# A change to a kernel

A Trainium2 kernel in raw Bass for eight cores. Each change is traced through the code before it is run; then its result is given, and at the end why.

## The inputs

The reference program's inputs, by name, type and shape, before any split over the cores:

~~~text
x: float32 [32, 64, 128]
ctx_1024: float32 [32, 1601, 128]
L0_xattn_Wq: float32 [128, 128]
L0_xattn_bq: float32 [128]
L0_xattn_Wk: float32 [128, 128]
L0_xattn_bk: float32 [128]
L0_xattn_Wv: float32 [128, 128]
L0_xattn_bv: float32 [128]
L0_xattn_Wo: float32 [128, 128]
L0_attn_w_qkv: float32 [128, 384]
L0_attn_b_qkv: float32 [384]
L0_attn_a_q: float32 [8, 16]
L0_attn_b_q: float32 [16, 8]
L0_attn_a_v: float32 [8, 16]
L0_attn_b_v: float32 [16, 8]
L0_attn_w_proj: float32 [128, 128]
L0_attn_b_proj: float32 [128]
L0_ffn_gate_w: float32 [8, 128]
L0_ffn_w1: float32 [8, 512, 128]
L0_ffn_w2: float32 [8, 128, 512]
L0_ffn_w3: float32 [8, 512, 128]
~~~

## The kernel

This version passes the check below. Parts that the changes do not touch are left out, as marked.

~~~python
from contextlib import ExitStack
import concourse.bass as bass
from concourse import mybir
import numpy as np
F32 = mybir.dt.float32
BF16 = mybir.dt.bfloat16
U32 = mybir.dt.uint32
I32 = mybir.dt.int32
ALU = mybir.AluOpType
ACT = mybir.ActivationFunctionType
AX = mybir.AxisListType
CORES = 8
B_ALL, N, C = 32, 64, 128
B = B_ALL // CORES
M = 1601
H, D = 16, 8
T = B * N
TILES = T // 128
PAIRS = H // 2
GROUPS = 2
GP = PAIRS // GROUPS
MT = -(-M // 128)
MPAD = MT * 128
# ... lines 24 to 27 left out
SLOT_STEP = 8
CELL = 64
MAX_ROWS = [6, 7, 14]
CUTS = [(0, 402), (402, 400), (802, 400), (1202, 399)]
NCUT = len(CUTS)
UC = GP * NCUT
# ... lines 34 to 61 stand in the diff
HT = HID // 128
EPS = 1e-5
ROOT_BITS = float(0x5f3759df)
ROOT_STEPS = 3
ROOT_OPS = 2 + 3 * ROOT_STEPS - 1
SCALE = float(D) ** -0.5
# ... lines 68 to 75 stand in the diff
STAGES = ["turn", "q", "k", "v", "s0", "s1", "w0", "w1", "values", "project", "turn again", "gate"]
STAGE = {name: n for n, name in enumerate(STAGES)}
A_FROM = GROUPS * (B // TILES) + 1
# ... lines 79 to 91 left out
BASE = [("WqT0", 128), ("WkT0", 128), ("bq0", 1), ("bk0", 1), ("block_heads", 2)]
# ... lines 93 to 97 left out
    return sum(w for _, w in pack)
def column(pack, name):
    at = 0
# ... lines 101 to 104 left out
INS = {
    "x": (T, C), "ctxT": (B, C, M), "first": (128, width(FIRST)), "base": (128, width(BASE)),
    "cross": (128, width(CROSS)),
    "self": (128, width(SELF)), "lora": (R, width(LORAS)),
    "W1T": (C, EXPERTS, HID), "W3T": (C, EXPERTS, HID), "W2T": (128, EXPERTS, HT, C),
}
def neighbour(b, g, k):
# ... lines 112 to 121 stand in the diff
    u = GROUPS * b + g
    chunks = [(u + 1, n) for n in range(ahead(u + 1), UC)] + [(u + 2, n) for n in range(ahead(u + 2))]
# ... lines 124 to 130 stand in the diff
        for g in range(GROUPS):
            order += [c for c in s1_chunks(b, g) if c]
    return order
S1_NUMBER = {c: n for n, c in enumerate(s1_order())}
def s1_bank(n):
    banks = FIRST_BANKS if n < UC else S1_BANKS
    return banks[n % len(banks)]
def s1_before(n):
    return max((i + 1 for i in range(n) if s1_bank(i) == s1_bank(n)), default=0)
def values_at():
    at, kept = {}, []
    for pair in range(MT * GROUPS * B // 2):
# ... lines 143 to 149 left out
def uses():
    out = [("m", 0, 0)]
    for b in range(B):
        for g in range(GROUPS):
            for s in range(MT):
                if (c := k_at(b, g, s)) is not None:
                    out.append(("k", b + 2, c))
                if g == 1 and s in V_AT and b + 1 < B:
# ... lines 158 to 164 stand in the diff
                out += [("a", 0, STAGE[n]) for n in SHARED if STAGE_AT[n] == MT * (GROUPS * b + g - A_FROM) + s]
# ... lines 166 to 175 stand in the diff
        return where.enter_context(nc.sbuf_tensor(name, shape, dt))
    def sem(name):
        return ctx.enter_context(nc.semaphore(name))
    def wait(eng, s, v):
        if v > 0:
            eng.wait_ge(s, v)
    def unit(b, g):
        return GROUPS * b + g
    def there(b, g=0):
        return 0 <= b < B
# ... lines 186 to 188 left out
        for name, at in STAGE_AT.items():
# ... lines 190 to 200 left out
    with ctx:
        x_all = sb("x_all", [128, TILES, C])
        first = sb("first_sb", [128, width(FIRST)])
        base = sb("base_sb", [128, width(BASE)])
# ... lines 205 to 209 left out
        def of_first(n):
            return first[:, column(FIRST, n)]
# ... lines 212 to 217 left out
        def of_base(n):
            return base[:, column(BASE, n)]
# ... lines 220 to 233 left out
        xnT = sb("xnT", [128, T])
        bo = sb("bo", [128, C])
        mxc = sb("mxc", [128, 2, GP, NCUT])
# ... lines 237 to 242 left out
        lwq = sb("lwq", [128, HG, BLOCKS, 32])
# ... lines 244 to 249 left out
        V2 = sb("V2", [128, B, PAIRS, 32])
# ... lines 251 to 264 left out
        Kpart = sb("Kpart", [128, 2, 3, M], BF16, where=early)
        Krest = sb("Krest", [128, NCUT, CUTS[0][1]], where=early)
        Qst = sb("Qst", [128, PAIRS, T], BF16, where=early)
        Kst = sb("Kst", [128, 2, PAIRS, MPAD], BF16, where=early)
        V = sb("V", [128, 2, MT, PAIRS, 32], where=early)
# ... lines 270 to 284 left out
        ps = ctx.enter_context(nc.psum_tensor("ps", [128, 8, 512], F32))
        psS2 = ps[:, 3:6, :]
        psO = ps[:, 6, :]
        psM = ps[:, 7, :]
        def k_bank(b, c):
            return psM if b >= 2 else ps[:, front_bank("k", b, c), :]
        def v_bank(b, c):
# ... lines 292 to 307 stand in the diff
        made = sem("made")
        warm_made = sem("warm_made")
        qst_made = sem("qst_made")
        nmp_made = sem("nmp_made")
        pads = sem("pads")
        ln_stat = sem("ln_stat")
# ... lines 314 to 316 left out
        ln_ev = sem("ln_ev")
        proj = sem("proj")
# ... lines 319 to 324 left out
        q0_proj = sem("q0_proj")
        q0_ev = sem("q0_ev")
        kmid_done = sem("kmid_done")
        kf_done = sem("kf_done")
        khi1_done = sem("khi1_done")
# ... lines 330 to 332 left out
        krest2_done = sem("krest2_done")
        kmid2_done = sem("kmid2_done")
        klo_done = sem("klo_done")
        bank_full = sem("bank_full")
        v_done = sem("v_done")
        s1_done = sem("s1_done")
        max_done = sem("max_done")
# ... lines 340 to 391 left out
        def inverse_deviations(eng, n):
            k = (n - 1) // 2
            y, x, t = (a[:, k:k + 1] for a in (rstd, var_eps, newton))
            done = ROOT_OPS * (n - 1)
            for step in range(ROOT_STEPS):
                eng.wait_ge(root, done + 3 * step + 2)
                eng.tensor_scalar(t, y, y, x, ALU.mult, ALU.mult).then_inc(root, 1)
                eng.wait_ge(root, done + 3 * step + 3)
                eng.tensor_scalar(t, t, -0.5, 1.5, ALU.mult, ALU.add).then_inc(root, 1)
                eng.wait_ge(root, done + 3 * step + 4)
                eng.tensor_tensor(y, y, t, ALU.mult).then_inc(root if step < ROOT_STEPS - 1 else ln_stat, 1)
            eng.wait_ge(ln_stat, 4 * n + 3)
        block = ctx.enter_context(nc.Block())
        @block.sync
        def _(sp):
# ... lines 407 to 419 stand in the diff
                for s in range(SLOTS):
                    sp.dma_start(Qst[s::SLOT_STEP, :, :], qparts[:, Q_PART[s], :]).then_inc(qall_in, 16)
            def k_slots(b, g, parts=(0, 1, 2)):
                for s in range(SLOTS):
                    if K_PART[s] in parts:
                        sp.dma_start(Kst[s::SLOT_STEP, b % 2, GP * g:GP * g + GP, 0:M],
                                     Kpart[group_rows(g), b % 2, K_PART[s], :]).then_inc(kst_in[b % 2][g], 16)
            def k_stack(b):
                sp.wait_ge(klo_done, NCUT * (b + 1))
# ... lines 429 to 438 stand in the diff
            k_slots(0, 0, (2,))
# ... lines 440 to 445 stand in the diff
            sp.wait_ge(klo_done, 2 * NCUT)
            k_slots(1, 0, (2,))
            k_slots(1, 1)
            sp.dma_start(selfw[:], t["self"]).then_inc(self_in, 16)
            sp.dma_start(lora[:], t["lora"]).then_inc(self_in, 16)
            sp.wait_ge(bank_full, 1 + USE["v", 0, NV - 1])
            sp.dma_start(ctx_of[3], t["ctxT"][3]).then_inc(ctx_in[3], 16)
            k_stack(2)
            sp.wait_ge(s2_done, pairs_with(0))
            sp.dma_start(W3T[:], t["W3T"]).then_inc(ffn_in, 16)
            k_stack(3)
            sp.wait_ge(bank_full, 1 + USE["v", 2, NV - 1])
            sp.dma_start(W1T[:], t["W1T"]).then_inc(ffn_in, 16)
            sp.wait_ge(bank_full, 1 + USE["v", B - 1, NV - 1])
            for done in kst_in[0]:
                sp.wait_ge(done, 2 * 16 * SLOTS)
            sp.dma_start(W2T[:], t["W2T"]).then_inc(ffn_in, 16)
            for k in range(TILES):
                sp.wait_ge(y_done, 1 + max(j for j, (e, tiles) in enumerate(JOBS) if k in tiles))
                sp.dma_start(out[128 * k:128 * k + 128], x_all[:, k, :]).then_inc(o_out, 16)
            sp.wait_ge(o_out, 16 * TILES)
        @block.gpsimd
# ... lines 468 to 491 stand in the diff
            def k_high(b, c):
                at, w = CUTS[c]
                n = NCUT * (b - 2) + c
                if c == 0:
                    for done in kst_in[b % 2]:
                        pool.wait_ge(done, 16 * SLOTS)
                pool.wait_ge(kf_done, NCUT * (b - 1) + c + 1)
                high, rest = Kpart[:, b % 2, 0, at:at + w], rest_of(b, c)
                nc.gpsimd.tensor_copy(high, rest).then_inc(khi2_done, 1)
# ... lines 501 to 506 stand in the diff
                pool.wait_ge(den_done, 3 * u + 3)
                nc.gpsimd.tensor_tensor(On[:, g, :], O[:, g, :], den[:, g, :], ALU.mult).then_inc(norm_done, 1)
                pool.wait_ge(norm_done, u + 1)
# ... lines 510 to 520 left out
            def k_rest(b, c):
                at, w = CUTS[c]
                pool.wait_ge(khi1_done, NCUT * b + c + 1)
                rest = rest_of(b, c)
# ... lines 525 to 530 stand in the diff
            k_rest(1, 0)
            for c in range(1, NCUT):
# ... lines 533 to 539 stand in the diff
                p = P2[:, n % 2, :].rearrange("p (a k) -> p a k", k=N)
                nc.gpsimd.tensor_tensor(p, p, den2[:, n % 2, :].unsqueeze(2).broadcast_to((128, 8, N)), ALU.mult)\
                  .then_inc(c_norm, 1)
# ... lines 543 to 553 stand in the diff
                if b == B - 1:
                    for n in range(2):
                        weights(n)
                divide(b, 0)
            divide(B - 1, 1)
# ... lines 559 to 563 left out
        def _(pe):
            mm = nc.tensor.matmul
            def turn_tiles(n, bank):
                pe.wait_ge(ln_stat, 4 * n + 4)
# ... lines 568 to 571 left out
            def bank(kind, b, c):
# ... lines 573 to 579 left out
                if last == "l":
                    read, count = ((lora_ev, 1), (wq2_done, 1), (lora_ev, 7), (lora_ev, 8))[cc]
                    pe.wait_ge(read, count)
# ... lines 583 to 586 left out
            def bank_in_front(kind, b, c):
                before = IN_RING.index((kind, b, c)) - 4
                if before >= 0:
                    last, bb, cc = IN_RING[before]
                    pe.wait_ge({("k", 0): krest0_done, ("k0", 0): k0_done, ("k", 1): kf_done}[last, bb], cc + 1)
# ... lines 592 to 599 stand in the diff
                at, w = CUTS[c]
                if b >= 2:
                    bank("k", b, c)
                else:
                    bank_in_front("k", b, c)
                if b and c == 0:
                    pe.wait_ge(ctx_in[b], 16)
                if b == 0 and c % HC == 0:
                    pe.wait_ge(ctx0_in[c // HC], 16)
                mm(k_bank(b, c)[:, 0:w], of_first("WkT"), ctx_of[b][:, at:at + w], start=True, stop=True)\
                    .then_inc(bank_full, 1)
            def v_chunk(b, c):
                if b:
                    bank("v", b, c)
                    pe.wait_ge(ctx_in[b], 16)
                else:
                    bank_in_front("v", 0, c)
                    if c == 0:
                        pe.wait_ge(cross_in, 16)
                for m in range(VT * c, min(VT * c + VT, MT)):
                    w = 128 if m < MT - 1 else LAST_ROWS
                    last = mm(v_bank(b, c)[0:w, 128 * (m - VT * c):128 * (m - VT * c) + 128],
                              ctx_of[b][:, 128 * m:128 * m + w], of_cross("WvT"), start=True, stop=True)
                last.then_inc(bank_full, 1)
            def first_s1(c):
                at, w = CUTS[c]
                for j in range(GP):
                    number = S1_NUMBER[0, 0, GP * c + j]
                    if j == 0:
                        pe.wait_ge(k0_done, c + 1)
                    if number == 0:
                        pe.wait_ge(q0_done, 1)
                    if number == FIRST_BANKS.index(7):
                        pe.wait_ge(proj_ev, 1)
                    wait(pe, max_done, s1_before(number))
                    block = slice(32 * j, 32 * j + 32)
                    mm(ps[:, s1_bank(number), 0:w], Q0[block, :], K0[block, at:at + w], start=True, stop=True)\
                        .then_inc(s1_done, 1)
            def s1(b, g, n):
                j, c = chunk_of(n)
                at, w = CUTS[c]
# ... lines 641 to 654 stand in the diff
                pe.wait_ge(nm_chain, 5 * unit(b, g) + 5)
                for j in range(GP):
                    swapped = j % 2 if b or g else 0
                    for h in range(2):
                        of = CELL * (h ^ swapped)
                        last = mm(psM[CELL * h:CELL * h + CELL, N * j:N * j + N], nmp[:, g, j, :], identb[:, of:of + CELL],
                                  start=True, stop=True)
# ... lines 662 to 675 stand in the diff
                                rows, at = CELL * h, GP * N * half + N * j
                                last = mm(psS2[k:k + KEYS, (2 * pair + h) % S2_BANKS, at:at + N],
                                          Kst[rows:rows + CELL, b % 2, GP * g + j, 128 * m + k:128 * m + k + KEYS],
                                          Qst[rows:rows + CELL, GP * g + j, N * b:N * b + N], start=True, stop=True)
                last.then_inc(s2_done, 1)
            def av(n):
                b, g, m = tile_of(n)
                if m == 0:
                    pe.wait_ge(v_done, NV * (b + 1))
                    pe.wait_ge(pads, FILLS.index(("V0", "V1")[b % 2]) + 1)
                    wait(pe, o_read, unit(b, g))
# ... lines 687 to 693 left out
            def project_out(b):
                bank("y", b, 0)
                pe.wait_ge(norm_done, unit(b, 1) + 1)
                r = N * (b % 2)
                for g in range(GROUPS):
                    for h in range(2):
                        last = mm(psM[r:r + N, 0:C], On[:, g, N * h:N * h + N], WoP[:, g, h, :],
                                  start=(g == 0 and h == 0), stop=(g == 1 and h == 1))
                last.then_inc(bank_full, 1)
            pe.wait_ge(warm_made, 1)
            for n in range(WARM):
# ... lines 705 to 731 stand in the diff
                    mm(psM[:, 0:128], of_cross("bv"), of_cross("WoT"), start=True, stop=True)
                    pe.wait_ge(self_in, 16 * 2)
                    mm(psM[:, 128:256], of_lora("aqT"), of_lora("bbq"), start=True, stop=True)
                    last = mm(psM[:, 256:384], of_lora("avT"), of_lora("bbv"), start=True, stop=True)
                if part == 1:
                    pe.wait_ge(lora_ev, 4)
                    last = mm(psM, of_self("wqT"), lwq[:].rearrange("p a b c -> p (a b c)"), start=True, stop=True)
# ... lines 739 to 744 left out
                if part == 3:
                    pe.wait_ge(lora_ev, 7)
                    last = mm(psM[:, 0:128], bv2[:], of_self("Wp"), start=True, stop=True)
                last.then_inc(bank_full, 1)
            def step(b, g):
                nxt = neighbour(b, g, 1)
                todo = s1_chunks(b, g)
                for m in range(MT):
# ... lines 753 to 762 stand in the diff
                    if g == 1 and m in V_AT and b + 1 < B:
                        v_chunk(b + 1, V_AT[m])
                    for tile in AV_AT.get(n, ()):
# ... lines 766 to 772 stand in the diff
                    if name := stage_at(late(b, g, m)):
                        stage(0, name)
            def stage(k, name):
                if k == 0 and name in SHARED:
                    bank("a", 0, STAGE[name])
                elif k == 0:
                    before = [n for n in STAGES[:STAGE[name]] if OWN_BANK.get(n) == OWN_BANK[name]]
                    pe.wait_ge(*(a_read(0, before[-1]) if before else (max_done, len(S1_NUMBER))))
                elif STAGE[name] < 2:
                    pe.wait_ge(max_done, len(S1_NUMBER))
                    pe.wait_ge(x1_done, B)
                else:
                    pe.wait_ge(*a_read(k, STAGES[STAGE[name] - 2]))
                to = a_bank(k, name)
# ... lines 787 to 789 left out
                elif name in ("q", "k"):
                    pe.wait_ge(ln_ev, 2 * k + 2)
                    w, done = (Wq2[:], q2_pe) if name == "q" else (of_self("wk"), k2_pe)
# ... lines 793 to 795 left out
                    last.then_inc(done, 1)
                elif name == "v":
                    pe.wait_ge(ln_ev, 2 * k + 2)
# ... lines 799 to 919 left out
        def _(act):
# ... lines 921 to 926 left out
            def evacuate(n, bank):
                act.wait_ge(ln_tr, n + 1)
                nc.scalar.activation(xnT[:, norm_columns(n)], bank[:, 0:128 * len(norm_tiles(n))], ACT.Copy)\
                  .then_inc(ln_ev, 1)
            def first_k_in(c):
                at, w = CUTS[c]
                act.wait_ge(bank_full, USE["k0", 0, c] + 1)
                nc.scalar.activation(K0[:, at:at + w], ps[:, front_bank("k0", 0, c), 0:w], ACT.Identity,
                                     bias=of_base("bk0")).then_inc(k0_done, 1)
            def k_in(b, c):
                at, w = CUTS[c]
                act.wait_ge(bank_full, USE["k", b, c] + 1)
                if b == 0:
                    nc.scalar.activation(Kpart[:, 0, 0, at:at + w], k_bank(0, c)[:, 0:w], ACT.Identity, bias=of_first("bk"))\
                      .then_inc(khi1_done, 1)
                    return
                if b > 1:
                    act.wait_ge(klo_done, NCUT * (b - 1) + c + 1)
                nc.scalar.activation(rest_of(b, c), k_bank(b, c)[:, 0:w], ACT.Identity, bias=of_first("bk"))\
                  .then_inc(kf_done, 1)
            def k_high(c):
                at, w = CUTS[c]
                act.wait_ge(kf_done, c + 1)
                nc.scalar.activation(Kpart[:, 1, 0, at:at + w], rest_of(1, c), ACT.Copy).then_inc(khi1_done, 1)
            def k_middle(b, c):
                at, w = CUTS[c]
                act.wait_ge(krest1_done if b else krest0_done, c + 1)
                nc.scalar.activation(Kpart[:, b, 1, at:at + w], rest_of(b, c), ACT.Copy).then_inc(kmid_done, 1)
            def v_in(b, c):
                n = min(VT, MT - VT * c)
                w = 128 if c < NV - 1 else LAST_ROWS
                act.wait_ge(bank_full, USE["v", b, c] + 1)
                if b >= 2 and c == 0:
                    act.wait_ge(av_done, MT * unit(b - 1, 0))
                nc.scalar.activation(V[0:w, b % 2, VT * c:VT * c + n, :, 0:16],
                                     v_bank(b, c)[0:w, 0:128 * n].rearrange("p (m a k) -> p m a k", a=PAIRS, k=16),
                                     ACT.Copy).then_inc(v_done, 1)
            def exp(n):
                act.wait_ge(s2_done, n // 2 + 1)
                wait(act, av_done, n // 2 * 2 + 2 - P_SLOTS)
                nc.scalar.activation(P[:, n % P_SLOTS, :], psS2[:, n % S2_BANKS, :], ACT.Exp).then_inc(exp_done, 1)
            def read_out(b, g):
                u = unit(b, g)
                act.wait_ge(av_done, MT * u + MT)
                wait(act, norm_done, u - 1)
                nc.scalar.activation(O[:, g, :], psO[:, 0:128], ACT.Copy).then_inc(o_read, 1)
            act.wait_ge(made, 1)
# ... lines 974 to 994 stand in the diff
                    last = nc.scalar.activation(K2[:, a, :], a_bank(k, "k")[:, 128 * a:128 * a + 128], ACT.Identity,
                                                bias=of_self("sbk")[:, a:a + 1])
                last.then_inc(k2_done, 1)
            def read(k, name):
                bank = a_bank(k, name)
                if name == "turn":
                    evacuate(2 * k + 1, bank)
# ... lines 1002 to 1009 left out
                elif name in ("w0", "w1") and k:
                    half = int(name == "w1")
                    act.wait_ge(c_tr, 2 * k + half + 1)
                    nc.scalar.activation(P2T[:, half, :], bank, ACT.Copy).then_inc(c_trv, 1)
# ... lines 1014 to 1022 left out
            for b in range(B):
                for g in range(GROUPS):
                    for m in range(MT):
                        prev, nxt = neighbour(b, g, -1), neighbour(b, g, 1)
# ... lines 1027 to 1046 left out
            def gate(n):
                act.wait_ge(h_pe, 2 * n + 1)
                wait(act, h_done, n - 1)
                nc.scalar.activation(sil[:, n % 2, :], ps[:, 1 + n % 2, :], ACT.Tanh, scale=0.5).then_inc(h_sil, 1)
# ... lines 1051 to 1076 left out
                gate(n)
        @block.vector
        def _(dve):
            v = nc.vector
# ... lines 1081 to 1087 stand in the diff
                    dve.wait_ge(*((x1_done, 2 * k + 2) if n % 2 else (x2_done, k + 1)))
                for m in norm_tiles(n):
                    last = v.bn_stats(stats[:, m, :], x_all[:, m, :])
                last.then_inc(ln_stat, 1)
                dve.wait_ge(ln_stat, 4 * n + 1)
                for m in norm_tiles(n):
                    last = v.bn_aggr(mv[:, m, :], stats[:, m, :])
                last.then_inc(ln_stat, 1)
                if n:
                    y, x = rstd[:, k:k + 1], var_eps[:, k:k + 1]
                    done = ROOT_OPS * (n - 1)
                    dve.wait_ge(ln_stat, 4 * n + 2)
                    v.tensor_scalar(x, mv[:, k, 1:2], EPS, None, ALU.add).then_inc(root, 1)
                    dve.wait_ge(root, done + 1)
                    v.tensor_scalar(y.bitcast(I32), x.bitcast(I32), -0.5, ROOT_BITS, ALU.mult, ALU.add).then_inc(root, 1)
            def norm_rows(n):
                if n == 0:
                    dve.wait_ge(ln_std, 1)
                    v.reciprocal(rstd[:], std[:]).then_inc(ln_stat, 1)
                dve.wait_ge(ln_stat, 4 * n + 3)
# ... lines 1108 to 1110 left out
                last.then_inc(ln_stat, 1)
# ... lines 1112 to 1115 left out
            def queries():
                dve.wait_ge(proj, 1)
                v.tensor_scalar(qf[:], psM[:, 0:T], of_first("bq"), SCALE, ALU.add, ALU.mult).then_inc(proj_ev, 1)
            def first_queries():
                dve.wait_ge(q0_proj, 1)
                v.tensor_scalar(q0f, ps[:, 0, T:T + N], of_base("bq0"), SCALE, ALU.add, ALU.mult).then_inc(q0_ev, 1)
                dve.wait_ge(q0_ev, 1)
                v.tensor_tensor(Q0.rearrange("p (h q) -> p h q", h=2), q0f.unsqueeze(1).broadcast_to((128, 2, N)),
                                of_base("block_heads").unsqueeze(2).broadcast_to((128, 2, N)), ALU.mult).then_inc(q0_done, 1)
            def k_rest(c):
                at, w = CUTS[c]
# ... lines 1127 to 1136 stand in the diff
                q = Qst[:, GP * g:GP * g + GP, N * b:N * b + N]
                v.tensor_tensor(q, psM[:, 0:GP * N].rearrange("p (j q) -> p j q", j=GP), q, ALU.add).then_inc(max_rows, 1)
            def chunk_max(b, g, n):
                j, c = chunk_of(n)
                number = S1_NUMBER[b, g, n]
# ... lines 1142 to 1147 stand in the diff
                v.tensor_reduce(nmf[:, g, :], mxc[:, g, :, :], AX.X, ALU.max, negate=True).then_inc(nm_chain, 1)
                dve.wait_ge(nm_chain, 5 * u + 1)
                dve.wait_ge(nmp_made, 1)
                v.tensor_copy(nmp[:, g, :, MAX_ROWS[0]], nmf[:, g, :]).then_inc(nm_chain, 1)
                dve.wait_ge(nm_chain, 5 * u + 2)
                v.tensor_tensor(nmf[:, g, :], nmf[:, g, :], nmp[:, g, :, MAX_ROWS[0]], ALU.subtract).then_inc(nm_chain, 1)
                dve.wait_ge(nm_chain, 5 * u + 3)
                v.tensor_copy(nmp[:, g, :, MAX_ROWS[1]], nmf[:, g, :]).then_inc(nm_chain, 1)
                dve.wait_ge(nm_chain, 5 * u + 4)
                v.tensor_tensor(nmp[:, g, :, MAX_ROWS[2]], nmf[:, g, :], nmp[:, g, :, MAX_ROWS[1]], ALU.subtract).then_inc(nm_chain, 1)
            def sums_up(b, g, half):
# ... lines 1159 to 1163 left out
                columns = den[:, g, N * half:N * half + N]
                v.reciprocal(columns, columns).then_inc(den_done, 1)
            def residual(b):
                dve.wait_ge(bank_full, USE["y", b, 0] + 1)
                dve.wait_ge(bo_done, 2)
# ... lines 1169 to 1182 stand in the diff
                dve.wait_ge(bank_full, USE["l", 0, part] + 1)
                if part == 0:
                    v.tensor_copy(bo[:], psM[:, 0:128]).then_inc(bo_done, 1)
                    v.tensor_tensor(lw[:], psM[:, 128:384].rearrange("p (a c) -> p a c", a=2),
# ... lines 1187 to 1195 left out
                    dve.wait_ge(pads, len(FILLS))
                    v.tensor_copy(lwq[:, :, :, 0:D], lw[:, 0, :].rearrange("p (i a d) -> p a i d", i=BLOCKS, d=D))\
                     .then_inc(lora_ev, 1)
                if part == 2:
                    v.tensor_copy(Wv2[:].rearrange("p h (a d) -> p h a d", d=D),
                                  psM[:, 0:128].rearrange("p (a h d) -> p h a d", h=2, d=D)).then_inc(lora_ev, 1)
                    v.tensor_copy(bv2[:], psM[:, 128:256]).then_inc(lora_ev, 1)
                    v.tensor_scalar(SBQ2[:], psM[:, 256:256 + 2 * HG].rearrange("p (a k) -> p a k", k=2)[:, :, 0], SCALE,
                                    None, ALU.mult).then_inc(lora_ev, 1)
                if part == 3:
                    v.tensor_tensor(bo2[:], psM[:, 0:C], of_self("bp"), ALU.add).then_inc(lora_ev, 1)
            def add_bias(k):
                dve.wait_ge(ln_stat, 4 * (2 * k + 1) + 4)
                v.tensor_tensor(x_all[:, k, :], x_all[:, k, :], bo2[:], ALU.add).then_inc(bo_done, 1)
            def read(k, name):
                bank = a_bank(k, name)
# ... lines 1212 to 1216 left out
                elif name in ("s0", "s1"):
# ... lines 1218 to 1223 left out
                    wait(dve, c_tr, 2 * k)
                    v.tensor_tensor(P2[:, half, :].rearrange("p (a k) -> p a k", k=N), scores,
                                    nm2[:, half, :].unsqueeze(2).broadcast_to((128, 8, N)), ALU.add).then_inc(c_sub, 1)
                elif name in ("w0", "w1") and k == 0:
                    half = int(name == "w1")
                    dve.wait_ge(c_tr, half + 1)
                    v.tensor_copy(P2T[:, half, :], bank).then_inc(c_trv, 1)
                elif name == "turn again" and k == 0:
                    dve.wait_ge(ln_tr, 3)
                    v.tensor_copy(xnT[:, 0:128], bank[:, 0:128]).then_inc(ln_ev, 1)
                elif name == "values" and k == 0:
                    dve.wait_ge(c_av, 1)
                    v.tensor_copy(O2[:].rearrange("p g q -> p (g q)"), bank[:, 0:GROUPS * 128]).then_inc(c_o, 1)
                elif name == "project":
                    dve.wait_ge(c_y, k + 1)
                    dve.wait_ge(bo_done, 3 + k)
                    v.tensor_tensor(x_all[:, k, :], bank[:, 0:C], x_all[:, k, :], ALU.add).then_inc(x2_done, 1)
            def sums(n):
                dve.wait_ge(c_exp, n + 1)
                wait(dve, c_norm, n - 1)
# ... lines 1244 to 1247 left out
            def step(b, g):
                prev, nxt = neighbour(b, g, -1), neighbour(b, g, 1)
                todo = s1_chunks(b, g)
                for m in range(MT):
# ... lines 1252 to 1254 left out
                    for _ in range(s1_at(b, g)[m]):
                        if chunk := todo.pop(0):
                            chunk_max(*chunk)
                            if chunk[2] == UC - 1:
# ... lines 1259 to 1269 stand in the diff
                    for n, at in NORM_AT.items():
                        if at[0] == tile:
                            statistics(n)
# ... lines 1273 to 1281 left out
            def best_two(k):
                done = 10 * k
                dve.wait_ge(g_pe, k + 1)
                v.tensor_copy(gs[:, k, :], a_bank(k, "gate")[:, 0:EXPERTS]).then_inc(g_chain, 1)
                dve.wait_ge(g_chain, done + 1)
                v.max(top[:, k, :], gs[:, k, :]).then_inc(g_chain, 1)
                dve.wait_ge(g_chain, done + 2)
                v.max_index(topi[:, k, :], top[:, k, :], gs[:, k, :]).then_inc(g_chain, 1)
                dve.wait_ge(g_chain, done + 3)
                v.tensor_copy(topf[:, k, :], topi[:, k, :])
                v.tensor_tensor(tw[:, 0, k:k + 1], top[:, k, 1:2], top[:, k, 0:1], ALU.subtract).then_inc(g_chain, 1)
            def combine(k):
                done = 10 * k
                dve.wait_ge(g_exp, k + 1)
                v.tensor_scalar(tw[:, 2, k:k + 1], tw[:, 1, k:k + 1], 1.0, None, ALU.add).then_inc(g_chain, 1)
                dve.wait_ge(g_chain, done + 5)
                v.reciprocal(tw[:, 2, k:k + 1], tw[:, 2, k:k + 1]).then_inc(g_chain, 1)
                dve.wait_ge(g_chain, done + 6)
                v.tensor_tensor(tw[:, 3, k:k + 1], tw[:, 1, k:k + 1], tw[:, 2, k:k + 1], ALU.mult).then_inc(g_chain, 1)
                dve.wait_ge(g_chain, done + 7)
# ... lines 1302 to 1376 left out
def kernel(**inputs):
# ... lines 1378 to 1380 left out
    xa, at, ff = "L0_xattn_", "L0_attn_", "L0_ffn_"
    f = np.float32
    rows = np.arange(128)
# ... lines 1384 to 1401 left out
    parts = {
# ... lines 1403 to 1414 left out
        "gateT": a[ff + "gate_w"].T, "iota": np.tile(np.arange(EXPERTS, dtype=f), (128, 1)),
# ... lines 1416 to 1437 left out
~~~

## The check

Each version is built for the chip and then run in the instruction-level simulator with its race detector on. The run must end, and the outputs must be finite and agree with the reference within bounds. A version can fail by a data race, a semaphore race, a deadlock, NaN or inf, wrong values, a read of memory that it has not written, or a refusal by the build. The simulator fills memory that was never written with NaN and refuses most reads of bytes that still belong to an earlier tile.

## Change 1, to the kernel above

~~~diff
--- before.py
+++ after.py
@@ -34,28 +34,26 @@
 HALVES = 2
 HC = NCUT // HALVES
 HALF = [(CUTS[HC * h][0], sum(w for _, w in CUTS[HC * h:HC * h + HC])) for h in range(HALVES)]
-S1_AT = [[2, 0, 2, 0, 2, 0, 2, 0, 2, 0, 2, 0, 4], [0, 4, 0, 2, 0, 2, 0, 2, 0, 2, 0, 4, 0]]
-S1_AT_FIRST = [[4, 0, 2, 0, 4, 0, 4, 0, 2, 0, 0, 0, 0], [0, 4, 0, 4, 0, 4, 0, 4, 0, 2, 0, 2, 0],
-               [4, 0, 2, 0, 4, 0, 2, 0, 2, 0, 2, 0, 4]]
-S1_AHEAD = {1: 0, 2: 0, 3: 4}
-M_AT = 9
-M_AT_FIRST = 11
+S1_AT = [[0, 0, 3, 0, 3, 0, 3, 0, 3, 0, 4, 0, 0], [0, 3, 0, 3, 0, 3, 0, 4, 0, 3, 0, 2, 0],
+         [3, 0, 3, 0, 3, 0, 3, 0, 2, 0, 2, 0, 2], [0, 3, 0, 3, 0, 3, 0, 3, 0, 3, 0, 3, 0],
+         [3, 0, 3, 0, 2, 0, 2, 0, 3, 0, 2, 0, 3], [0, 3, 0, 3, 0, 2, 0, 3, 0, 2, 0, 3, 0],
+         [3, 0, 2, 0, 2, 0, 2, 0, 2, 0, 2, 0, 3], [0] * MT]
+S1_AHEAD = {1: 0, 2: 0, 3: 2, 4: 4, 5: 6}
+M_AT = [11, 12, 11, 10, 9, 9, 9]
 K_AT = {(0, 0): 0, (0, 3): 1, (0, 6): 2, (1, 0): 3}
-KMID_AT = {(0, 3): 0, (0, 6): 1, (0, 9): 2, (1, 3): 3}
-K_AT_FIRST = {(0, 3): 0, (0, 6): 1, (0, 9): 2, (1, 0): 3}
-KMID_AT_FIRST = {(0, 6): 0, (0, 9): 1, (0, 12): 2, (1, 3): 3}
-K1_MID_AT = {1: 2, 2: 3}
+K_AT_FIRST = {(0, 5): 0, (0, 7): 1, (0, 9): 2, (1, 0): 3}
+K1_MID_AT = {0: 0, 1: 1, 2: 2, 3: 3}
 V_AT = {1: 0, 3: 1, 5: 2, 7: 3}
-L_AT = {(0, 1, 10): 0, (1, 1, 10): 1, (1, 1, 12): 2, (2, 0, 2): 3}
-SUMS_AT = {6: 0, 8: 1}
+L_AT = {(0, 1, 10): 0, (1, 1, 12): 1, (2, 0, 2): 2, (2, 0, 4): 3}
+SUMS_AT = {5: 0, 6: 1}
 S2_BANKS = 3
-FIRST_BANKS = [0, 1, 2, 7]
+FIRST_BANKS = [0, 1, 6, 7]
 S1_BANKS = [0, 1, 2]
 AV_LAG = 2
 P_SLOTS = 8
 READ_OUT_AT = [3, 4]
 KEYS = 64
-Y_AT = 11
+Y_AT = [None, 9, 11, 11]
 VT = 4
 NV = -(-MT // VT)
 EXPERTS, HID = 8, 512
@@ -68,8 +66,8 @@
 LORA = 2.0
 R = 16
 BLOCKS = 4
-FILLS = ["pad", "V0", "V1", "lwq", "V2"]
-WARM = 40
+FILLS = ["V0", "V1", "lwq", "V2"]
+WARM = 64
 ONES_TWICE = 1.0019378662109375
 HG = H // BLOCKS
 SUM_ROWS = [16 + n % 16 for n in range(32)]
@@ -112,10 +110,8 @@
     return divmod(GROUPS * b + g + k, GROUPS)
 def k_at(b, g, m):
     return (K_AT if b else K_AT_FIRST).get((g, m)) if b + 2 < B else None
-def k_middle_at(b, g, m):
-    return (KMID_AT if b else KMID_AT_FIRST).get((g, m)) if b + 2 < B else None
 def m_at(b, g):
-    return M_AT if b or g else M_AT_FIRST
+    return M_AT[GROUPS * b + g] if GROUPS * b + g < len(M_AT) else None
 def ahead(u):
     return S1_AHEAD.get(u, UC // 2)
 def s1_chunks(b, g):
@@ -124,7 +120,7 @@
     return [(*divmod(v, GROUPS), n) if v < GROUPS * B else None for v, n in chunks]
 def s1_at(b, g):
     u = GROUPS * b + g
-    return S1_AT_FIRST[u] if u < len(S1_AT_FIRST) else S1_AT[g]
+    return S1_AT[u]
 def s1_order():
     order = [(0, 0, n) for n in range(UC)]
     for b in range(B):
@@ -158,7 +154,7 @@
                     out.append(("v", b + 1, V_AT[s]))
                 if s == m_at(b, g) and (g == 0 or b + 1 < B):
                     out.append(("m", b + g, 1 - g))
-                if g == 0 and s == Y_AT and b:
+                if g == 0 and s == Y_AT[b]:
                     out.append(("y", b - 1, 0))
                 if (b, g, s) in L_AT:
                     out.append(("l", 0, L_AT[b, g, s]))
@@ -166,10 +162,11 @@
     out.append(("y", B - 1, 0))
     return out
 ORDER = uses()
-IN_RING = [(kind, b, c) for kind, b in (("k", 0), ("k0", 0), ("k", 1), ("v", 0)) for c in range(NCUT)]
-USE = {u: n for n, u in enumerate(IN_RING + [u for u in ORDER if u[0] != "a" and u not in IN_RING])}
+IN_RING = [("k0", 0, 0), ("k", 0, 0), ("k", 0, 1), ("k0", 0, 1), ("k", 0, 2), ("k", 0, 3), ("k0", 0, 2), ("k0", 0, 3)]
+IN_RING += [("k", 1, c) for c in range(NCUT)] + [("v", 0, c) for c in range(NV)]
+USE = {u: n for n, u in enumerate(IN_RING[:-1] + [("m", 0, 0), IN_RING[-1]] + [u for u in ORDER[1:] if u[0] != "a"])}
 def front_bank(kind, b, c):
-    return 3 + IN_RING.index((kind, b, c)) % 4
+    return 2 + IN_RING.index((kind, b, c)) % 4
 def perceiver(nc, t, out):
     ctx = ExitStack()
     def sb(name, shape, dt=F32, where=ctx):
@@ -292,16 +289,16 @@
             return psM if b else ps[:, front_bank("v", b, c), :]
         def rest_of(b, c):
             return (Krest if b else Krest0)[:, c, 0:CUTS[c][1]]
-        def ones_of(g):
-            return Kst[:, 0, GP * g:GP * g + GP, :].rearrange("p j m -> p (j m)").bitcast(F32)
+        def ones_of(n, g):
+            return Kst[:, n, GP * g:GP * g + GP, :].rearrange("p j m -> p (j m)").bitcast(F32)
         x_in = sem("x_in")
         first_in = sem("first_in")
         base_in = sem("base_in")
         cross_in = sem("cross_in")
         self_in = sem("self_in")
         ffn_in = sem("ffn_in")
-        ones_in = sem("ones_in")
-        ones_made = [sem(f"ones_made{g}") for g in range(GROUPS)]
+        ones_made = sem("ones_made")
+        ones_made2 = sem("ones_made2")
         ident_made = sem("ident_made")
         ctx0_in = [sem(f"ctx0_in{h}") for h in range(HALVES)]
         ctx_in = [sem(f"ctx_in{n}") for n in range(B)]
@@ -407,13 +404,10 @@
             sp.dma_start(x_all[:], t["x"].rearrange("(n p) c -> p n c", p=128)).then_inc(x_in, 16)
             for h, (at, w) in enumerate(HALF):
                 sp.dma_start(ctx_of[0][:, at:at + w], t["ctxT"][0, :, at:at + w]).then_inc(ctx0_in[h], 16)
-            sp.dma_start(base[:], t["base"]).then_inc(base_in, 16)
+                if h == 0:
+                    sp.dma_start(base[:], t["base"]).then_inc(base_in, 16)
             sp.dma_start(ctx_of[1], t["ctxT"][1]).then_inc(ctx_in[1], 16)
             sp.dma_start(cross[:], t["cross"]).then_inc(cross_in, 16)
-            for done in ones_made:
-                sp.wait_ge(done, 1)
-            for row in MAX_ROWS[:2]:
-                sp.dma_start(Kst[row::SLOT_STEP, 1, :, :], Kst[row::SLOT_STEP, 0, :, :]).then_inc(ones_in, 16)
             def group_rows(g):
                 return slice(C // GROUPS * g, C // GROUPS * (g + 1))
             def q_slots():
@@ -429,10 +423,12 @@
                 for g in range(GROUPS):
                     sp.wait_ge(s2_done, pairs_with(unit(b - 2, g)))
                     k_slots(b, g)
-            sp.wait_ge(khi1_done, NCUT)
-            k_slots(0, 0, (0,))
             sp.wait_ge(split, 4)
             q_slots()
+            sp.wait_ge(khi1_done, NCUT)
+            sp.wait_ge(ones_made, 1)
+            sp.wait_ge(ones_made2, 1)
+            k_slots(0, 0, (0,))
             sp.wait_ge(kmid_done, NCUT)
             k_slots(0, 0, (1,))
             sp.wait_ge(klo_done, NCUT)
@@ -440,6 +436,7 @@
             k_slots(0, 1)
             sp.dma_start(ctx_of[2], t["ctxT"][2]).then_inc(ctx_in[2], 16)
             sp.wait_ge(khi1_done, 2 * NCUT)
+            sp.wait_ge(ones_made2, 1 + GROUPS)
             k_slots(1, 0, (0,))
             sp.wait_ge(kmid_done, 2 * NCUT)
             k_slots(1, 0, (1,))
@@ -468,24 +465,28 @@
         def _(pool):
             def fill(name):
                 rows, value = {
-                    "pad": (Kst[:, 1, :, M:MPAD], 1.0), "V0": (V[:, 0, :, :, 16:32], 1.0), "V1": (V[:, 1, :, :, 16:32], 1.0),
+                    "V0": (V[:, 0, :, :, 16:32], 1.0), "V1": (V[:, 1, :, :, 16:32], 1.0),
                     "lwq": (lwq[:].rearrange("p a b c -> p (a b c)"), 0.0),
                     "V2": (V2[:].rearrange("p a b c -> p (a b c)"), 0.0),
                 }[name]
                 nc.gpsimd.memset(rows, value).then_inc(pads, 1)
                 pool.wait_ge(pads, FILLS.index(name) + 1)
-            fill("pad")
-            nc.gpsimd.memset(ones_of(1), ONES_TWICE).then_inc(ones_made[1], 1)
-            pool.wait_ge(ones_made[1], 1)
-            nc.gpsimd.memset(Qst[:].rearrange("p j t -> p (j t)").bitcast(F32), 0.0).then_inc(qst_made, 1)
-            pool.wait_ge(qst_made, 1)
+            def ones(n, g, count):
+                nc.gpsimd.memset(ones_of(n, g), ONES_TWICE).then_inc(ones_made2, 1)
+                pool.wait_ge(ones_made2, count)
+            ones(0, 1, 1)
             pool.wait_ge(first_in, 16)
             nc.gpsimd.tensor_copy(identb[:], ident).then_inc(ident_made, 1)
             pool.wait_ge(ident_made, 1)
+            nc.gpsimd.memset(Qst[:].rearrange("p j t -> p (j t)").bitcast(F32), 0.0).then_inc(qst_made, 1)
+            pool.wait_ge(qst_made, 1)
+            pool.wait_ge(ln_stat, 4)
+            ones(1, 0, 2)
             def k_low(b, c):
                 at, w = CUTS[c]
                 n = NCUT * b + c
-                pool.wait_ge(*((kmid_done, n + 1) if b < 2 else (kmid2_done, n + 1 - 2 * NCUT)))
+                if b < 2:
+                    pool.wait_ge(kmid_done, n + 1)
                 nc.gpsimd.tensor_tensor(Kpart[:, b % 2, 2, at:at + w], rest_of(b, c),
                                         Kpart[:, b % 2, 1, at:at + w], ALU.subtract).then_inc(klo_done, 1)
                 pool.wait_ge(klo_done, n + 1)
@@ -501,6 +502,8 @@
                 pool.wait_ge(khi2_done, n + 1)
                 nc.gpsimd.tensor_tensor(rest, rest, high, ALU.subtract).then_inc(krest2_done, 1)
                 pool.wait_ge(krest2_done, n + 1)
+                nc.gpsimd.tensor_copy(Kpart[:, b % 2, 1, at:at + w], rest).then_inc(kmid2_done, 1)
+                pool.wait_ge(kmid2_done, n + 1)
             def divide(b, g):
                 u = unit(b, g)
                 wait(pool, x1_done, b)
@@ -525,6 +528,7 @@
                 nc.gpsimd.tensor_tensor(rest, rest, Kpart[:, b, 0, at:at + w], ALU.subtract).then_inc(krest1_done, 1)
                 pool.wait_ge(krest1_done, c + 1)
             query_parts()
+            ones(1, 1, 3)
             for c in range(NCUT):
                 k_low(0, c)
             fill("V0")
@@ -533,7 +537,7 @@
                 k_rest(1, c)
                 k_low(1, c - 1)
             k_low(1, NCUT - 1)
-            for name in FILLS[2:]:
+            for name in FILLS[1:]:
                 fill(name)
             def weights(n):
                 pool.wait_ge(c_sum, 2 * n + 2)
@@ -543,11 +547,10 @@
                 pool.wait_ge(c_norm, n + 1)
             for b in range(B):
                 for c in range(NCUT):
+                    if c == HC and b:
+                        divide(b - 1, 1)
                     if b + 2 < B:
                         k_high(b + 2, c)
-                    if c == HC - 1 and b:
-                        divide(b - 1, 1)
-                    if b + 2 < B:
                         k_low(b + 2, c)
                 if b == B // TILES:
                     inverse_deviations(pool, 1)
@@ -592,8 +595,8 @@
             def first_k_chunk(c):
                 at, w = CUTS[c]
                 bank_in_front("k0", 0, c)
-                if c == 0:
-                    pe.wait_ge(base_in, 16)
+                if c % HC == 0:
+                    pe.wait_ge(ctx0_in[c // HC], 16)
                 mm(ps[:, front_bank("k0", 0, c), 0:w], of_base("WkT0"), ctx_of[0][:, at:at + w],
                    start=True, stop=True).then_inc(bank_full, 1)
             def k_chunk(b, c):
@@ -641,14 +644,13 @@
                 number = S1_NUMBER[b, g, n]
                 if n == 0:
                     pe.wait_ge(kst_in[b % 2][g], 16 * SLOTS * (b // 2 + 1))
-                wait(pe, max_done, s1_before(number + 1))
-                for k in range(2):
-                    pair = GP * g + j + k
-                    for h in range(2):
-                        rows, to = CELL * h, CELL * (h ^ k)
-                        last = mm(ps[to:to + CELL, s1_bank(number + k), 0:w], Qst[rows:rows + CELL, pair, N * b:N * b + N],
-                                  Kst[rows:rows + CELL, b % 2, pair, at:at + w], start=True, stop=True)
-                    last.then_inc(s1_done, 1)
+                wait(pe, max_done, s1_before(number))
+                pair = GP * g + j
+                for h in range(2):
+                    rows, to = CELL * h, CELL * (h ^ j % 2)
+                    last = mm(ps[to:to + CELL, s1_bank(number), 0:w], Qst[rows:rows + CELL, pair, N * b:N * b + N],
+                              Kst[rows:rows + CELL, b % 2, pair, at:at + w], start=True, stop=True)
+                last.then_inc(s1_done, 1)
             def max_to_rows(b, g):
                 if b or g:
                     bank("m", b, g)
@@ -662,14 +664,14 @@
                 last.then_inc(bank_full, 1)
             def s2(pair):
                 wait(pe, exp_done, 2 * pair - 1)
+                if pair < 2:
+                    pe.wait_ge(v_done, NV - 1 + pair)
                 for half in range(2):
                     b, g, m = tile_of(2 * pair + half)
                     if m == 0:
                         pe.wait_ge(max_rows, unit(b, g) + 1)
                         if b == 0:
                             pe.wait_ge(kst_in[0][g], 16 * SLOTS)
-                        if unit(b, g) == 0:
-                            pe.wait_ge(v_done, NV)
                     for j in range(GP):
                         for k in range(0, 128, KEYS):
                             for h in range(2):
@@ -705,27 +707,32 @@
                 mm(ps[:, 2, 0:128], warm[:], warm[:], start=True, stop=True)
             pe.wait_ge(first_in, 16)
             turn_tiles(0, ps[:, 0, :])
+            pe.wait_ge(ln_ev, 1)
+            pe.wait_ge(base_in, 16)
+            mm(ps[:, 0, T:T + N], of_base("WqT0"), xnT[:, 0:N], start=True, stop=True).then_inc(q0_proj, 1)
+            mm(psM[:, 0:T], of_first("WqT"), xnT[:], start=True, stop=True).then_inc(proj, 1)
+            first_k_chunk(0)
             k_chunk(0, 0)
             k_chunk(0, 1)
-            pe.wait_ge(ln_ev, 1)
-            mm(psM[:, 0:T], of_first("WqT"), xnT[:], start=True, stop=True).then_inc(proj, 1)
-            pe.wait_ge(base_in, 16)
-            mm(ps[:, 0, T:T + N], of_base("WqT0"), xnT[:, 0:N], start=True, stop=True).then_inc(q0_proj, 1)
+            first_s1(0)
+            first_k_chunk(1)
             k_chunk(0, 2)
             k_chunk(0, 3)
-            first_k_chunk(0)
-            for c in range(1, NCUT):
-                first_k_chunk(c)
-                first_s1(c - 1)
-            first_s1(NCUT - 1)
-            for c in range(NCUT):
-                k_chunk(1, c)
-            for c in range(NV):
+            first_s1(1)
+            first_k_chunk(2)
+            first_k_chunk(3)
+            first_s1(2)
+            k_chunk(1, 0)
+            k_chunk(1, 1)
+            first_s1(3)
+            k_chunk(1, 2)
+            k_chunk(1, 3)
+            for c in range(NV - 1):
                 v_chunk(0, c)
             pe.wait_ge(ident_made, 1)
             max_to_rows(0, 0)
+            v_chunk(0, NV - 1)
             pe.wait_ge(qall_in, 16 * SLOTS)
-            pe.wait_ge(ones_in, 16 * 2)
             def into_projections(part):
                 bank("l", 0, part)
                 if part == 0:
@@ -753,10 +760,8 @@
                     n = MT * unit(b, g) + m
                     if n % 2 == 0:
                         s2(n // 2)
-                    for _ in range(s1_at(b, g)[m] // 2):
-                        chunk = todo[0]
-                        todo = todo[2:]
-                        if chunk:
+                    for _ in range(s1_at(b, g)[m]):
+                        if chunk := todo.pop(0):
                             s1(*chunk)
                     if (c := k_at(b, g, m)) is not None:
                         k_chunk(b + 2, c)
@@ -766,7 +771,7 @@
                         av(tile)
                     if m == m_at(b, g) and there(*nxt):
                         max_to_rows(*nxt)
-                    if g == 0 and m == Y_AT and b:
+                    if g == 0 and m == Y_AT[b]:
                         project_out(b - 1)
                     if (b, g, m) in L_AT:
                         into_projections(L_AT[b, g, m])
@@ -974,21 +979,28 @@
             load_table(ACT.Sqrt, 0)
             deviations()
             load_table(ACT.Exp, 1)
+            evacuate(0, ps[:, 0, :])
+            act.wait_ge(base_in, 16)
+            first_k_in(0)
             k_in(0, 0)
-            evacuate(0, ps[:, 0, :])
-            for c in range(1, NCUT):
-                k_in(0, c)
-            act.wait_ge(base_in, 16)
-            for c in range(NCUT):
+            k_in(0, 1)
+            first_k_in(1)
+            k_middle(0, 0)
+            k_in(0, 2)
+            k_in(0, 3)
+            k_middle(0, 1)
+            for c in range(HC, NCUT):
                 first_k_in(c)
                 k_middle(0, c)
-            for c in range(NCUT):
+            k_in(1, 0)
+            k_in(1, 1)
+            k_high(0)
+            k_high(1)
+            for c in range(HC, NCUT):
                 k_in(1, c)
                 k_high(c)
             for c in range(NV):
                 v_in(0, c)
-                if c < 2:
-                    k_middle(1, c)
             def keys(k, tiles):
                 act.wait_ge(k2_pe, k + 1)
                 for a in tiles:
@@ -1081,7 +1093,7 @@
             v.memset(warm[:], 0.0).then_inc(warm_made, 1)
             v.memset(eps[:], EPS).then_inc(made, 1)
             v.memset(nmp[:].rearrange("p g j k -> p (g j k)").bitcast(F32), 0.0).then_inc(nmp_made, 1)
-            v.memset(ones_of(0), ONES_TWICE).then_inc(ones_made[0], 1)
+            v.memset(ones_of(0, 0), ONES_TWICE).then_inc(ones_made, 1)
             def statistics(n):
                 if n:
                     k = (n - 1) // 2
@@ -1127,10 +1139,6 @@
                 dve.wait_ge(khi1_done, c + 1)
                 v.scalar_tensor_tensor(rest_of(0, c), k_bank(0, c)[:, 0:w], of_first("bk"), Kpart[:, 0, 0, at:at + w],
                                        ALU.add, ALU.subtract).then_inc(krest0_done, 1)
-            def k_middle(b, c):
-                at, w = CUTS[c]
-                dve.wait_ge(krest2_done, NCUT * (b - 2) + c + 1)
-                v.tensor_copy(Kpart[:, b % 2, 1, at:at + w], rest_of(b, c)).then_inc(kmid2_done, 1)
             def rows(b, g):
                 dve.wait_ge(bank_full, USE["m", b, g] + 1)
                 dve.wait_ge(qall_in, 16 * SLOTS)
@@ -1142,6 +1150,13 @@
                 dve.wait_ge(s1_done, number + 1)
                 v.tensor_reduce(mxc[:, g, j, c:c + 1], ps[:, s1_bank(number), 0:CUTS[c][1]], AX.X, ALU.max)\
                  .then_inc(max_done, 1)
+            def first_max(c):
+                for j in range(0, GP, 2):
+                    number = S1_NUMBER[0, 0, GP * c + j]
+                    bank = s1_bank(number)
+                    dve.wait_ge(s1_done, number + 2)
+                    v.tensor_reduce(mxc[:, 0, j:j + 2, c], ps[:, bank:bank + 2, 0:CUTS[c][1]], AX.X, ALU.max)\
+                     .then_inc(max_done, 2)
             def split_max(b, g):
                 u = unit(b, g)
                 dve.wait_ge(max_done, S1_NUMBER[b, g, UC - 1] + 1)
@@ -1169,14 +1184,15 @@
                 r = N * (b % 2)
                 x = x_all[r:r + N, b // 2, :]
                 v.tensor_tensor(x, psM[r:r + N, 0:C], x, ALU.add).then_inc(x1_done, 1)
+            first_queries()
+            queries()
             k_rest(0)
-            queries()
             k_rest(1)
-            first_queries()
-            for c in range(HC, NCUT):
-                k_rest(c)
-            for n in range(UC):
-                chunk_max(0, 0, n)
+            first_max(0)
+            k_rest(2)
+            k_rest(3)
+            for c in range(1, NCUT):
+                first_max(c)
             split_max(0, 0)
             rows(0, 0)
             def into_projections(part):
@@ -1259,11 +1275,9 @@
                                 split_max(*chunk[:2])
                     if m in SUMS_AT and there(*prev):
                         sums_up(*prev, SUMS_AT[m])
-                    if m == m_at(b, g) + 1 and there(*nxt):
+                    if there(*nxt) and m == min(m_at(b, g) + 1, MT - 1):
                         rows(*nxt)
-                    if (c := k_middle_at(b, g, m)) is not None:
-                        k_middle(b + 2, c)
-                    if g == 0 and m == Y_AT + 1 and b:
+                    if g == 0 and b and m == Y_AT[b] + 1:
                         residual(b - 1)
                     if L_AT.get((b, g, m), 1) != 1:
                         into_projections(L_AT[b, g, m])
~~~

### Trace

1. The hunks, in order.
   - Constants: `S1_AT` becomes one row per unit. `S1_AHEAD`, `M_AT` (now a list), `K_AT_FIRST`, `K1_MID_AT`, `L_AT`, `SUMS_AT`, `Y_AT` and `FIRST_BANKS = [0, 1, 6, 7]` change.
   - `FILLS` loses "pad"; `WARM` is 64.
   - Helpers: `k_middle_at` goes, `m_at` and `s1_at` index by unit, `uses()` reads `Y_AT[b]`.
   - `IN_RING`, `USE` and `front_bank` (banks 2 to 5) are reordered.
   - `ones_of(n, g)` covers both Kst planes; semaphores `ones_made`, `ones_made2` replace `ones_in`.
   - Sync: the DMAs of the ones rows go; q_slots moves ahead of k_slots(0,0,(0,)); there are new waits on the ones.
   - GpSimd: the ones memsets, the middle part of K for b >= 2, and a later `divide(b - 1, 1)`.
   - TensorE: front order, single-chunk `s1`, and `v_done` waits in `s2`.
   - ScalarE: front order; `k_middle(1, c)` leaves the front.
   - VectorE: `first_max` with `then_inc(max_done, 2)`, front order, and `rows` at `min(m_at(b, g) + 1, MT - 1)`.

2. Ones and pads of Kst. Does every byte exist before `s2` or `s1` reads it? Plane 0 group 0 is written by VectorE (`ones_made` 1) and plane 0 group 1 by `ones(0, 1, 1)`. Sync waits for both before `k_slots(0, 0, (0,))`. Plane 1 comes from `ones(1, 0, 2)` and `ones(1, 1, 3)`, and Sync waits for `1 + GROUPS` = 3 before `k_slots(1, 0, (0,))`. Each memset covers all MPAD columns, so the pad is included. TensorE reaches Kst only behind `kst_in`. Closed.

3. Front ring. The order is k0.0, k.0, k.1, k0.1, k.2, k.3, k0.2, k0.3, k1.0-3, v.0-3, in banks 2 to 5 cyclically. TensorE issues exactly that order, with m(0,0) between v.2 and v.3, and `USE` inserts `("m", 0, 0)` at the same place. Reuse waits: index 4 waits `k0_done` 1, index 5 `krest0_done` 1, index 7 `k0_done` 2, index 11 `k0_done` 4, index 15 `kf_done` 4. Each names the last reader of its bank. Closed.

4. Could the front block on itself? TensorE stops in first_s1(0) for `k0_done` 1, `q0_done` and `proj_ev`. ScalarE runs evacuate and then first_k_in(0). VectorE runs first_queries and queries. first_s1(1) needs `max_done` 1 to 4. VectorE gives these in first_max(0), after k_rest(1), which needs `khi1_done` 2 from k_in(0,1), whose matmul precedes first_s1(0). first_max(1) sits behind k_rest(3), which needs k.3, issued before first_s1(1). Nothing blocks here.

5. `first_max`: numbers 0,1 use banks 0,1 and numbers 2,3 use banks 6,7, so `bank:bank + 2` is right. The output `mxc[:, 0, j:j + 2, c]` is [128, 2]. The wait is `s1_done` number + 2. The increment of 2 comes from one in-order engine. The Trainium skill's overview lists compute semaphores as incrementing by 1, but names no failure for 2, so a small doubt remains.

6. Banks handed on from the front to the steps. S1 number 17 uses bank 2, last held by v.0, and `s1_before(17)` is 0. Who orders it? s2(0) runs earlier on TensorE with `v_done` >= NV - 1 + 0 = 3, which covers v.0 as well as v.1 and v.2 in banks 3 and 4. s2(1) writes banks 5 and 3 and waits `v_done` 4. psO is bank 6, read by first_max before `nm_chain` reaches 5. Closed by the new lines in `s2`.

7. GpSimd, b >= 2. `k_high` now writes part 1 and waits `kmid2_done`, so `k_low` needs no wait of its own. Overwriting Kpart is guarded by `kst_in[b % 2]` at c == 0. divide(0,1) now sits before k_high(3,2) and needs sums at m = 6 of unit 2. project_out(0) at m = 9 follows that. No fault.

8. Chunk totals. With `S1_AHEAD`, units 0 to 6 need 16, 18, 18, 18, 18, 16, 16 entries. The rows sum to 16, 18, 18, 18, 18, 16, 16. The next unit's last chunk falls at m = 10, 9, 8, 7, 6, 5, 6, each before `M_AT` = 11, 12, 11, 10, 9, 9, 9. So `max_to_rows` itself never waits on a later chunk.

9. Does `rows` come early enough for `s2`? MT is 13, so `s2(n // 2)` at even n computes tiles n and n + 1. At a unit's m = 12 with even n, the second tile is m = 0 of the next unit, and `pe.wait_ge(max_rows, unit(b, g) + 1)` asks for that unit's rows already. This happens for units 0, 2, 4 and 6 (n = 12, 38, 64, 90). `tile_of` itself is left out, but `av_done, MT * u + MT` fixes the same numbering.
   - Unit 0: `M_AT[0]` = 11, rows(0,1) at VectorE's m = 12. `S1_AT[0][12]` is 0, so VectorE reaches `rows` without a new chunk. No block.
   - Unit 4: `M_AT` 9, rows at m = 10. Unit 6: the same. Fine.
   - Unit 2: `M_AT[2]` = 11, rows(1,1) at m = 12, and `S1_AT[2][12]` = 2. This one needs following.

10. Unit 2, m = 12, in detail. The chunk list is unit 3's n = 2..15 (14 entries) plus unit 4's n = 0..3. Through m = 10 the row uses 3+3+3+3+2+2 = 16, so at m = 12 the entries are (2,0,2) and (2,0,3), which are real chunks, not None.
    - TensorE at n = 38 first runs s2(19). Its second half is tile 39, unit 3, m == 0, so it waits `max_rows` >= 4. Only afterwards comes `for _ in range(s1_at(b, g)[m])` with `s1(2,0,2)`.
    - VectorE at m = 12 first runs `chunk_max(2,0,2)`. S1 issues before it are 16 + 16 + 18 + 16 = 66, so it waits `s1_done` >= 67. Only after both chunks comes `if there(*nxt) and m == min(m_at(b, g) + 1, MT - 1): rows(*nxt)`.
    - `max_rows` is incremented once per `rows`: (0,0), (0,1), (1,0) give 3. The fourth is rows(1,1), behind the blocked chunk_max.
    - `s1_done` stands at 66 and the 67th increment is behind the blocked s2(19).

11. Can anything else break the cycle? Both waits are at the head of their in-order instruction streams. The Trainium skill's TensorE page limits its reordering to pulling LDWEIGHTS ahead, with matmuls in program order, so the s1 matmul cannot pass. In the printed lines only `rows` raises `max_rows`. The old schedule had `M_AT = 9` for this unit, putting `rows` at m = 10, and its early case (`M_AT_FIRST` = 11) had a 0 at m = 12. So the conflict is new.

12. Odd units: unit 1 has `rows` in the same m = 12 as `max_to_rows(1,0)`. n = 25 is odd, s2(13) comes in the next step, and `S1_AT[1][12]` is 0. No block.

13. Weighing. Steps 2 to 8 leave the front and bank hand-over sound. The increment of 2 in step 5 is only a slight doubt. Step 10 is certain on every schedule: TensorE waits for `max_rows` 4 and VectorE for `s1_done` 67, each behind the other. The forecast is a deadlock near the end of unit 2, before any output is stored.

Verdict before the run: it deadlocks (chance of passing: 4 in 100).

### Result

The version deadlocked.

~~~text
DeadlockException: Deadlock detected!
simulate(): machine quiescent with 46 timeline(s) still parked — deadlock:
  core 0 I-121: parked on SemWait { wait: SyncWait { sync_type: semaphore, id: 145, ant_name: Some("klo_done"), wait_mode: sem_ge_imm, wait_value: Some(16), wait_reg: None }, receive_overhead_ns: 0 }
  core 0 I-1611: parked on SemWait { wait: SyncWait { sync_type: semaphore, id: 151, ant_name: Some("max_rows"), wait_mode: sem_ge_imm, wait_value: Some(4), wait_reg: None }, receive_overhead_ns: 29 }
~~~

## Trying a fix

Step 10 found this: `max_rows` 4 is the wait in s2(19), while rows(1,1) stands behind chunk_max(2,0,2) at m = 12. `klo_done` 16 is Sync's `k_stack(3)`, downstream of it. Of the list's entries only `M_AT[2]` = 11 is at fault; 10 puts `rows` at m = 11.

~~~diff
--- before.py
+++ after.py
@@ -40,5 +40,5 @@
          [3, 0, 2, 0, 2, 0, 2, 0, 2, 0, 2, 0, 3], [0] * MT]
 S1_AHEAD = {1: 0, 2: 0, 3: 2, 4: 4, 5: 6}
-M_AT = [11, 12, 11, 10, 9, 9, 9]
+M_AT = [11, 12, 10, 10, 9, 9, 9]
 K_AT = {(0, 0): 0, (0, 3): 1, (0, 6): 2, (1, 0): 3}
 K_AT_FIRST = {(0, 5): 0, (0, 7): 1, (0, 9): 2, (1, 0): 3}
~~~

VectorE now reaches rows(1,1) at m = 11, where `S1_AT[2]` has 0, before the chunks of m = 12. Unit 3's last chunk comes at m = 8, so its maxima are ready. The y use at m = 9 still precedes the m use, and residual(0) at VectorE's m = 10 needs nothing behind it. `uses()` follows `m_at`. Left-out readers and faults later than unit 2, which the deadlock hid, are the remaining risk. Chance of passing: 82 in 100.

The patched version passed the check.

The run confirms that the cycle is gone and that no second fault shows in the simulator; the patched version was not run on a chip. The patch cures the fault: `rows(1, 1)` now precedes the chunks of m = 12, with no wait added. It gives up one slot of distance before `max_to_rows(1, 1)`, and no other part of the change. The other units that look ahead, 0, 4 and 6, need no mending.

## Why change 1 failed

The rule that decides is in the code's waits: a wait at the head of an in-order engine holds all that follows it, so the `rows` that `s2` needs must come before any VectorE wait on a later matmul.

In the first kernel `M_AT = 9` protected this unit, with `rows` in slot 10 ahead of the chunks of slot 12. A chip would hang too; not run.

The trace in hindsight. The forecast was right, and steps 9 and 10 decided it. The message confirms the wait for `max_rows`; the `s1_done` side rests on the recount of the code, and the passing run bears it out. Step 9 rested on the left-out `tile_of`; the wait value agrees with its numbering. The doubt in step 5 about `then_inc(max_done, 2)` is settled for the simulator only, because the patched version keeps that line and passes. The trace did not mention the parked `klo_done` wait, which follows from the same stall.

To carry over. When a schedule table moves work between slots of in-order engines, check each slot in which `s2` looks ahead to the next unit's first tile. The `rows` that it waits for must precede any VectorE wait on matmuls issued after that `s2`.
